# Weighted graph aggregation layer followed by a top-two mixture-of-experts feed-forward layer

A Trainium2 kernel in raw Bass, and a series of changes to it. Each change is traced through the code, then its result is given.

The kernel is written with one instruction stream per engine, and counting semaphores order the streams. Edges are sorted by matmuls with one-hot operands, GpSimd gathers node rows by indirect DMA, TensorE forms weighted sums in `bank[5]` and `bank[6]`, and VectorE adds them into `RA`. Meanwhile, and on through routing, SyncE stages each expert's weights, ScalarE writes their scaled fp16 high parts into `Wall`, and VectorE writes the fp16 remainders, counted by `w_hi` and `w_done`. After normalization and routing, each group of 128 expert slots is gathered, transposed, multiplied by W1 in `up`, passed through Gelu, multiplied by W2 in `down` and scaled by its gate in `y_rows`. Two buffers per stage after the gather let consecutive slot tiles overlap, with `h_split`, `down_mm`, `y_out` and `y_free` guarding their reuse.

## The inputs

The reference program's inputs, by name, type and shape:

~~~text
x: float32 [3125, 256]
src: int32 [50000]
dst: int32 [50000]
edge_weight: float32 [50000]
L0_gnn_W1: float32 [256, 256]
L0_gnn_b1: float32 [256]
L0_gnn_W2: float32 [256, 256]
L0_gnn_b2: float32 [256]
L0_gnn_eps: float32 [1]
L0_gnn_offset: float32 [256]
L0_gnn_scale: float32 [256]
L0_ffn_Wr: float32 [256, 8]
L0_ffn_br: float32 [8]
L0_ffn_ln_g: float32 [8, 256]
L0_ffn_ln_b: float32 [8, 256]
L0_ffn_W1: float32 [8, 256, 1024]
L0_ffn_b1: float32 [8, 1024]
L0_ffn_W2: float32 [8, 1024, 256]
L0_ffn_b2: float32 [8, 256]
~~~

## The kernel

This version passes the check below. Parts that the changes do not touch are left out, as marked.

~~~python
from contextlib import ExitStack
import numpy as np
import concourse.bass as bass
from concourse import mybir
ALU = mybir.AluOpType
ACT = mybir.ActivationFunctionType
AX_X = mybir.AxisListType.X
F32 = mybir.dt.float32
F16 = mybir.dt.float16
BF16 = mybir.dt.bfloat16
I32 = mybir.dt.int32
U32 = mybir.dt.uint32
P = 128
def moe_gnn_program(nc, x, src, dst, edge_weight, gW1, gb1, gW2, gb2, geps, goffset, gscale,
                    Wr, br, ln_g, ln_b, W1, b1, W2, b2, out):
    N, D = x.shape
    E = src.shape[0]
    NE, _, H = W1.shape
    KC, HC = D // P, H // P
    NT = (N + P - 1) // P
    LAST = N - (NT - 1) * P
    NB = NT
    U = 8
    HALF = U // 2
    EC_FULL = (E + P - 1) // P
    EC = (EC_FULL + U - 1) // U * U
# ... lines 27 to 32 left out
    COLS, SLOTS, CSTART = (C0, C1), (S0, S1), (0, C0)
    CMAX, SMAX = max(COLS), max(SLOTS)
    KTOP = 2
    LN_EPS, GNN_EPS = 1e-5, 1e-10
    RC = KTOP * NT
    FT = (N * KTOP + NE * (P - 1)) // P
    XR = 4
    FT += -FT % XR
    WSCALE = 32.0
    WE = 2 * KC * H
    assert WE == 2 * HC * D
    PREP2 = (S1 // U - 1 - 2 * NE) // 2
    G = 5
    assert NT % G == 0 and 0 < PREP2 < NE
    xl_d = nc.dram_tensor("xl_d", (N, D), F32, kind="Internal").ap()
    xn_d = nc.dram_tensor("xn_d", (N + P, D), F32, kind="Internal").ap()
    sum_d = nc.dram_tensor("sum_d", (N + P, D), F32, kind="Internal").ap()
    biasrow_d = nc.dram_tensor("biasrow_d", (3, (NE + 1) * D), BF16, kind="Internal").ap()
    with ExitStack() as ctx:
        def sb(name, shape, dt):
            return ctx.enter_context(nc.sbuf_tensor(name, shape, dt))
        def sem(name):
            return ctx.enter_context(nc.semaphore(name))
        bank = [ctx.enter_context(nc.psum_tensor(f"bank{i}", [P, 512], F32)) for i in range(8)]
        Wall = sb("Wall", [P, 2 * NE * WE], F16)
        RA = sb("RA", [P, NT * D], F32)
        RB = sb("RB", [P, NT * D], F32)
        gbuf = sb("gbuf", [P, U, D], F32)
        stage = sb("stage", [P, KC * H], F32)
        W2BASE = NE * WE
        def f32view(t, at, n):
            return t[:, 2 * at:2 * (at + n)].bitcast(F32)
        w2f = W2BASE // 2
        x_in = f32view(Wall, w2f, NT * D).rearrange("p (t d) -> p t d", d=D)
        xl = f32view(Wall, w2f + NT * D, NT * D).rearrange("p (t d) -> p t d", d=D)
        acc = RA[:, :].rearrange("p (t d) -> p t d", d=D)
        h2, xn = acc, acc
        x1 = RB[:, :].rearrange("p (t d) -> p t d", d=D)
        NBC = NB * CMAX
        e_oh = Wall[:, 0:NBC]
        e_cum = Wall[:, NBC:2 * NBC]
        e_pos = Wall[:, 2 * NBC:4 * NBC].bitcast(F32)
        e_oh1 = Wall[:, 4 * NBC:5 * NBC]
        PAY = 5
        epay = RB[:, 0:EC * PAY].rearrange("p (c k) -> p c k", k=PAY)
        e16 = RB[:, 0:EC * PAY].bitcast(F16).rearrange("p (c k two) -> p c k two", k=PAY, two=2)
        eb16 = RB[:, 0:EC * PAY].bitcast(BF16).rearrange("p (c k two) -> p c k two", k=PAY, two=2)
        nwords, wwords = e16[:, :, 2, :], eb16[:, :, 3, :]
        at = EC * PAY
        SR = U
        WT_ON_DVE = (3, 7)
        HI_ON_POOL = (0, 2, 4, 6)
        lo_hot = RB[:, at:at + SR * P // 2].bitcast(F16).rearrange("p (s n) -> p s n", s=SR)
        at += SR * P // 2
        lo_node = RB[:, at:at + SR * P].rearrange("p (s n) -> p s n", s=SR)
# ... lines 88 to 91 left out
        at += SR * P // 2
        hi16 = RB[:, at:at + SR * SMAX // 2].bitcast(F16).rearrange("p (s n) -> p s n", s=SR)
        at += SR * SMAX // 2
        assert at <= NT * D
        rec_i, rec_f = [], []
        at = w2f + 2 * NT * D
        for c in range(2):
            rec_i.append(f32view(Wall, at, SLOTS[c]).bitcast(I32))
            at += SLOTS[c]
            rec_f.append(f32view(Wall, at, 2 * SLOTS[c]).rearrange("p (c k) -> p c k", k=2))
            at += 2 * SLOTS[c]
        assert w2f + PREP2 * WE // 2 <= w2f + 2 * NT * D
        gw1 = f32view(Wall, at, KC * D).rearrange("p (c n) -> p c n", c=KC)
        gw2 = f32view(Wall, at + KC * D, KC * D).rearrange("p (c n) -> p c n", c=KC)
        at += 2 * KC * D
        gb2_rows = f32view(Wall, at, D // 2).bitcast(BF16)[0:3, :]
        gsc_bc, gof_bc = (f32view(Wall, at + k * D, D) for k in range(1, 3))
        assert at + 3 * D <= NE * WE
        xs = [RA[:, q * D:(q + 1) * D] for q in range(XR)]
        at = XR * D
        xhi, xlo, hhi, hlo, h32, ysb = [], [], [], [], [], []
        for q in range(2):
            for lst, n in ((xhi, D // 2), (xlo, D // 2), (hhi, H // 2), (hlo, H // 2)):
                lst.append(RA[:, at:at + n].bitcast(F16))
                at += n
            h32.append(RA[:, at:at + H])
            at += H
            ysb.append(RA[:, at:at + D])
            at += D
        assert at <= NT * D
        aggT, h1T, xT = ([stage[:, (2 * k + q) * D:(2 * k + q + 1) * D] for q in range(2)] for k in range(3))
        ident = sb("ident", [P, P], F32)
        ones = sb("ones", [P, P], F32)
        above = sb("above", [P, P], F32)
        upto = sb("upto", [32, 32], F32)
        iota_i = RA[:, 0:256].bitcast(I32)
        iota_f = sb("iota_f", [P, P], F32)
        iota_h = sb("iota_h", [P, 256], F16)
        tile_at = sb("tile_at", [P, NT], F32)
        part_i = sb("part_i", [P, 1], F32)
        zero_h = sb("zero_h", [P, 256], F16)
        one_h = sb("one_h", [P, 1], F16)
        one_b = sb("one_b", [3, P], BF16)
        Sw = sb("Sw", [P, 4, P], F32)
        pay_slot = sb("pay_slot", [P, 2, HALF, PAY], F32)
        idx_slot = sb("idx_slot", [P, U], I32)
        rec_slot = sb("rec_slot", [P, 2, HALF, 2], F32)
        blk_tab = [sb(f"blk_tab{c}", [1, SLOTS[c] // HALF], I32) for c in range(2)]
        exp_tab = sb("exp_tab", [1, FT // XR], I32)
        exp_row = sb("exp_row", [1, FT + XR + FT // XR], F32)
        biasT = sb("biasT", [P, P], F32)
        b1T = sb("b1T", [P, NE * HC], F32)
        BC = (NE + 1) * D // P
        b2raw = sb("b2raw", [P, BC], F32)
        b2parts = sb("b2parts", [P, 3, BC], BF16)
        b2rows = gbuf[0:3, U // 2:, :].rearrange("p a d -> p (a d)").bitcast(BF16)
        spare = sb("spare", [P, 1], F32)
        slot_tok = sb("slot_tok", [P, FT], I32)
        slot_gate = sb("slot_gate", [P, FT], F32)
        eps1 = sb("eps1", [P, 1], F32)
        Wr_sb = sb("Wr_sb", [P, KC, NE], F32)
# ... lines 153 to 165 left out
        at += 68
        past = small[0:32, at:at + P].bitcast(F16)
        blk_row = stage[0:1, 1600:1600 + SMAX]
        assert at + P <= 4 * P
        gate = sb("gate", [P, 2, NT], F32)
        rows_in = stage[:, 0:P]
        ei = [stage[:, (k + 1) * 400:(k + 1) * 400 + EC].bitcast(I32) for k in range(3)]
        e_src, e_dst, e_tmp = ei
        ew = gbuf[:, 0:2, :].rearrange("p a d -> p (a d)")[:, 0:EC]
        blk_h = gbuf[:, 2:4, :].rearrange("p a d -> p (a d)")[:, 0:EC // 2].bitcast(F16)
        pos_i = gbuf[:, 6:8, :].rearrange("p a d -> p (a d)")[:, 0:CMAX].bitcast(I32)
        pos_j = gbuf[:, 6:8, :].rearrange("p a d -> p (a d)")[:, CMAX:2 * CMAX].bitcast(I32)
        rt = gbuf[:, :, :].rearrange("p a d -> p (a d)")
        def rslice(k, n):
            return rt[:, 200 * k:200 * k + n]
        lg = rslice(0, NT * NE).rearrange("p (t e) -> p t e", e=NE)
        eq = rslice(1, NT * NE).rearrange("p (t e) -> p t e", e=NE)
        cand = rslice(2, NT * NE).rearrange("p (t e) -> p t e", e=NE)
        topv = rslice(3, 2 * NT).rearrange("p (k t) -> p k t", k=2)
        topi = rslice(4, 2 * NT).rearrange("p (k t) -> p k t", k=2)
        r_ok = rslice(5, NT)
        r_e = rslice(6, NT)
        r_oh = rt[:, 1400:1400 + NE * RC // 2].bitcast(F16)
        r_cum = rt[:, 1600:1600 + NE * RC // 2].bitcast(F16)
        r_pos = rt[:, 0:NE * RC]
        pos_f = rslice(2, RC)
        pos_hi, pos_lo, node_no = (rt[:, 450 + 50 * k:450 + 50 * k + RC] for k in range(3))
        pos_n = rslice(3, RC).bitcast(I32)
        slot_lo = RB[:, :].rearrange("p (c n) -> p c n", n=P)
        slot_hi = RA[:, 0:RC * 2 * FT].rearrange("p (c k n) -> p c k n", k=2, n=FT)
        SCH = RC // 5
        edges_in = sem("edges_in")
        x_loaded = sem("x_loaded")
        sums_done = sem("sums_done")
        stats_done = sem("stats_done")
        var_ready = sem("var_ready")
        root_done = sem("root_done")
        x1_done = sem("x1_done")
        hhi_done = sem("hhi_done")
        g_scaled = sem("g_scaled")
        small_in = sem("small_in")
        const_done = sem("const_done")
        dve_step = sem("dve_step")
        act_step = sem("act_step")
        pool_step = sem("pool_step")
        xl_scaled = sem("xl_scaled")
        xl_done = sem("xl_done")
# ... lines 213 to 240 left out
        staged = sem("staged")
        w_hi = sem("w_hi")
        w_done = sem("w_done")
        b1_mm = sem("b1_mm")
# ... lines 245 to 263 left out
        slot_lo_built = sem("slot_lo_built")
        slot_hi_built = sem("slot_hi_built")
        slot_gate_built = sem("slot_gate_built")
        slots_mm = sem("slots_mm")
        slots_ready = sem("slots_ready")
        b2_in = sem("b2_in")
        b2_ready = sem("b2_ready")
        xs_in = [sem(f"xs_in{q}") for q in range(XR)]
        ft_mm = sem("ft_mm")
        fx_hi = sem("fx_hi")
        fx_split = sem("fx_split")
        up_mm = sem("up_mm")
        gelu_done = sem("gelu_done")
        h_split = sem("h_split")
        down_mm = sem("down_mm")
        y_out = sem("y_out")
        y_free = sem("y_free")
        y_added = [sem(f"y_added{q}") for q in range(2)]
        out_done = sem("out_done")
        block = ctx.enter_context(nc.Block())
        FULL = (NT - 1) * P
        STORES = 16 * 2 * (NT // G + 1)
        @block.sync
        def _(sp):
            pcols = EC_FULL
            rows = E // pcols
            rest = E - rows * pcols
            sp.wait_ge(const_done, 1)
            for a, t in ((src, e_src), (dst, e_dst), (edge_weight, ew)):
                sp.dma_start(t[0:rows, 0:pcols], a[0:rows * pcols].rearrange("(p c) -> p c", c=pcols)
                             ).then_inc(edges_in, 16)
# ... lines 295 to 329 left out
            with sp.Fori(0, PREP2) as e:
                sp.wait_ge(w_done, 4 * e + 2)
                sp.dma_start(stage[:, :].rearrange("p (a c h) -> p a c h", a=1, c=KC),
                             w1_v[:, bass.ds(e, 1), :, :]).then_inc(staged, 16)
                sp.wait_ge(w_done, 4 * e + 4)
                sp.dma_start(stage[:, :].rearrange("p (a c d) -> p a c d", a=1, c=HC),
                             w2_v[:, bass.ds(e, 1), :, :]).then_inc(staged, 16)
            with sp.Fori(PREP2, NE) as e:
                sp.wait_ge(w_done, 2 * e + 2 * PREP2 + 2)
                sp.dma_start(stage[:, :].rearrange("p (a c h) -> p a c h", a=1, c=KC),
                             w1_v[:, bass.ds(e, 1), :, :]).then_inc(staged, 16)
            sp.wait_ge(recs_taken, 2)
            sp.dma_start(x1[:, 0:NT - 1, :], x[0:FULL, :].rearrange("(t p) d -> p t d", p=P)).then_inc(x_again, 16)
# ... lines 343 to 354 left out
            with sp.Fori(0, NE - PREP2) as e:
                sp.wait_ge(w_done, 2 + 2 * NE + 2 * PREP2 + 2 * e)
                sp.dma_start(stage[:, :].rearrange("p (a c d) -> p a c d", a=1, c=HC),
                             w2_v[:, bass.ds(e + PREP2, 1), :, :]).then_inc(staged, 16)
            sp.wait_ge(slot_hi_built, RC // SCH)
            sp.dma_start(b2rows, biasrow_d[:, 0:NE * D]).then_inc(b2_in, 16)
            for q in range(2):
                sp.wait_ge(y_added[q], 16 * (FT // 2))
# ... lines 363 to 365 left out
        def _(pool):
            steps = [0]
            def link(ins):
                steps[0] += 1
                ins.then_inc(pool_step, 1)
                pool.wait_ge(pool_step, steps[0])
# ... lines 372 to 417 left out
            def gathers(tiles, before):
                with pool.Fori(0, tiles // U) as i:
                    for j in range(U):
                        if j % 2 == 0:
                            pool.wait_ge(idx_ready, before // 2 + 4 * i + j // 2 + 1)
                        pool.wait_ge(agg_mm, before + U * i + j + 1)
                        pool.sem_inc(slot_claimed, 1)
                        pool.indirect_dma_start(
                            out=gbuf[:, j, :], out_offset=None, in_=xl_d,
                            in_offset=bass.IndirectOffsetOnAxis(ap=idx_slot[:, j:j + 1].bitcast(U32), axis=0),
                        ).then_inc(gathered[j], 16)
# ... lines 429 to 447 left out
            def node_rows(t):
                return bass.IndirectOffsetOnAxis(ap=slot_tok[:, t:t + 1].bitcast(U32), axis=0)
            def gather(t):
                pool.indirect_dma_start(out=xs[t % XR], out_offset=None, in_=xn_d, in_offset=node_rows(t)
                                        ).then_inc(xs_in[t % XR], 16)
            for t in range(XR):
                gather(t)
            for t in range(FT):
                if t + XR < FT:
                    pool.wait_ge(ft_mm, 2 + t + 1)
                    gather(t + XR)
                pool.wait_ge(y_out, 2 + t + 1)
                if t:
                    pool.wait_ge(y_added[(t - 1) % 2], 16 * ((t - 1) // 2 + 1))
# ... lines 462 to 465 left out
        def _(pe):
# ... lines 467 to 474 left out
            def prefixes(nth, B, S):
                pe.wait_ge(counts_ready, nth)
                mm(misc[:, 0:B], above[:, :], cnt[:, 0:B], start=True, stop=True)
                mm(misc[:, 32:32 + B], ones[:, :], cnt[:, 0:B], start=True, stop=True)
                mm(misc[0:B, 64:65], cnt[:, 0:B], ones[:, 0:1], start=True, stop=True).then_inc(counts_mm, 1)
                pe.wait_ge(room_ready, nth)
                mm(misc[0:B, 96:97], upto[0:B, 0:B], room_f[0:B, 32:33], start=True, stop=True).then_inc(ends_mm, 1)
                pe.wait_ge(past_ready, nth)
                mm(misc[0:1, 128:128 + S], one_h32[0:B, :], past[0:B, 0:S], start=True, stop=True).then_inc(table_mm, 1)
            one_h32 = one_h[0:32, :]
            prefixes(1, NB, S0)
# ... lines 486 to 489 left out
            def clear(S):
                for k in range(5):
                    mm(bank[k][:, 0:S], zero_h[:, 0:P], zero_h[:, 0:S], start=True, stop=False, skip_group_check=True)
            def sort_step(c, S, s, hi=0):
                pe.wait_ge(sort_built, c + 1)
                pe.wait_ge(words_built, c + 1)
                if S == S0 and s in HI_ON_POOL:
                    pe.wait_ge(hi_built, hi + 1)
                node = lo_node[:, s, :].bitcast(F16).rearrange("p (n two) -> p n two", two=2)
                wt = lo_wt[:, s, :].bitcast(BF16).rearrange("p (n two) -> p n two", two=2)
                for k, left in enumerate((node[:, :, 1], node[:, :, 0], wt[:, :, 1], wt[:, :, 0], lo_rest[:, s, :])):
                    m = mm(bank[k][:, 0:S], left, hi16[:, s, 0:S], start=False, stop=False, skip_group_check=True)
                m.then_inc(sort_mm, 1)
            def agg_step(g, gi, j):
                pe.wait_ge(sw_built, g + 1)
                pe.wait_ge(agg_added, g + 1)
                pe.wait_ge(gathered[j], gi)
                mm(bank[5 + j % 2][:, 0:D], Sw[:, j % 4, :], gbuf[:, j, :], start=True, stop=True).then_inc(agg_mm, 1)
            clear(S0)
            with pe.Fori(0, C0 // U) as i:
# ... lines 510 to 517 left out
            def eight(i):
                for j in range(U):
                    agg_step(S0 + U * i + j, 16 * (S0 // U + i + 1), j)
            def ln_b_product(e, a, load):
                pe.wait_ge(staged, 16 * (load + 1))
                pe.wait_ge(w_done, 2 * load + a + 2)
                for hc in range(HC // 2):
                    for kc in range(KC):
                        w = kc * H + (HC // 2 * a + hc) * P
                        m = mm(misc[:, hc:hc + 1], stage[:, w:w + P],
                               biasT[:, bass.ds(80 + KC * e + kc, 1)], start=kc == 0, stop=kc == KC - 1)
                m.then_inc(b1_mm, 1)
# ... lines 530 to 542 left out
            for n in range(-2, NT + 2 * G + 3):
# ... lines 544 to 569 left out
                if 0 <= t < NT:
# ... lines 571 to 574 left out
                    for kc in range(KC):
                        m = mm(bank[4][:, 0:D], h1T[t % 2][:, kc * P:kc * P + P], gw2[:, kc, :],
                               start=False, stop=kc == KC - 1)
                    m.then_inc(h2_mm, 1)
                t = n - 2 * G - 3
                if 0 <= t < NT:
                    pe.wait_ge(r_out, t + 1)
                    for kc in range(KC):
                        m = mm(misc[:, t * NE:(t + 1) * NE], xT[t % 2][:, kc * P:kc * P + P], Wr_sb[:, kc, :],
                               start=kc == 0, stop=kc == KC - 1)
                    m.then_inc(lg_mm, 1)
            prefixes(3, NE, FT)
            for c in range(RC):
                if c % 2 == 0:
                    pe.wait_ge(slot_lo_built, c // 2 + 1)
                if c % SCH == 0:
                    pe.wait_ge(slot_hi_built, c // SCH + 1)
                    pe.wait_ge(slot_gate_built, c // SCH + 1)
                m = mm(bank[0][:, 0:2 * FT], slot_lo[:, c, :], slot_hi[:, c, :, :].rearrange("p k n -> p (k n)"),
                       start=c == 0, stop=c == RC - 1)
            m.then_inc(slots_mm, 1)
            def turn(t, q, n):
                pe.wait_ge(xs_in[q], 16 * n)
                pe.wait_ge(fx_split, t + 1)
                for kc in range(KC):
                    m = nc.tensor.transpose(bank[6 + q % 2][:, kc * P:kc * P + P], xs[q][:, kc * P:kc * P + P], ident[:, :])
                m.then_inc(ft_mm, 1)
            def experts(group):
                word = pe.value_load(exp_tab[0:1, bass.ds(group, 1)], min_val=0, max_val=NE ** (XR + 1) - 1)
                return [(word // NE ** k) % NE for k in range(XR + 1)]
            def up(t, q, ex):
                e = pe.snap(ex * WE)
                pe.wait_ge(fx_split, 2 + t + 1)
                for hb in range(2):
                    pe.wait_ge(gelu_done, 2 * t + hb + 1)
                    for hc in range(HC // 2 * hb, HC // 2 * (hb + 1)):
                        o = bank[2 * q + hb][:, (hc % 4) * P:(hc % 4) * P + P]
                        for kc in range(KC):
                            w = [Wall[:, bass.ds(e + (part * KC + kc) * H + hc * P, P)] for part in range(2)]
                            xh, xo = xhi[q][:, kc * P:kc * P + P], xlo[q][:, kc * P:kc * P + P]
                            mm(o, w[0], xh, start=kc == 0, stop=False)
                            mm(o, w[0], xo, start=False, stop=False)
                            m = mm(o, w[1], xh, start=False, stop=kc == KC - 1)
                    m.then_inc(up_mm, 1)
            def down(t, q, ex):
                ew2 = pe.snap(ex * WE + W2BASE)
                eb = pe.snap(ex * D)
                pe.wait_ge(y_out, t + 1)
                mm(bank[4 + q][:, 0:D], one_b[:, :], b2rows[:, bass.ds(eb, D)], start=True, stop=False)
                pe.wait_ge(h_split, 2 + t + 1)
                for hc in range(HC):
                    w = [Wall[:, bass.ds(ew2 + part * HC * D + hc * D, D)] for part in range(2)]
                    hh, hl = hhi[q][:, hc * P:hc * P + P], hlo[q][:, hc * P:hc * P + P]
                    mm(bank[4 + q][:, 0:D], hh, w[0], start=False, stop=False)
                    mm(bank[4 + q][:, 0:D], hh, w[1], start=False, stop=False)
                    m = mm(bank[4 + q][:, 0:D], hl, w[0], start=False, stop=hc == HC - 1)
                m.then_inc(down_mm, 1)
            turn(0, 0, 1)
            turn(1, 1, 1)
            up(0, 0, experts(0)[0])
            pe.wait_ge(w_done, 2 + 4 * NE)
            pe.wait_ge(b2_in, 80)
            with pe.Fori(0, FT // XR - 1) as i:
                ex = experts(i)
                for q in range(XR):
                    turn(XR * i + q + 2, (q + 2) % XR, i + 1 + (q + 2) // XR)
                    up(XR * i + q + 1, (q + 1) % 2, ex[q + 1])
                    down(XR * i + q, q % 2, ex[q])
            ex = experts(FT // XR - 1)
            for q in range(XR):
                t = FT - XR + q
# ... lines 646 to 651 left out
        def _(act):
            steps = [0]
            def link(ins):
                steps[0] += 1
                ins.then_inc(act_step, 1)
                act.wait_ge(act_step, steps[0])
            act.nop().then_inc(gelu_done, 4)
            def root(nth, lo, hi):
                act.wait_ge(var_ready, nth)
                act.activation(rstd[:, lo:hi], lnt[:, 2, lo:hi], ACT.Sqrt).then_inc(root_done, 1)
            act.wait_ge(x_loaded, 32)
            for t in range(NT):
                act.activation(xl[:, t, :], x_in[:, t, :], ACT.Copy, accum_out=mean1[:, t:t + 1]).then_inc(sums_done, 1)
            act.wait_ge(sums_done, NT)
            link(act.activation(nmr[:, :], mean1[:, :], ACT.Copy, scale=-1.0 / D))
            for t in range(NT):
                act.activation(xl[:, t, :], x_in[:, t, :], ACT.Square, bias=nmr[:, t:t + 1],
# ... lines 669 to 671 left out
            act.wait_ge(small_in, 112)
            act.activation(eps1[:, :], eps1[:, :], ACT.Copy, bias=1.0).then_inc(eps_ready, 1)
            with act.Fori(0, NT // G) as g:
                for k in range(G):
                    t = G * g + k
                    act.activation(xl[:, bass.ds(t, 1), :], x_in[:, bass.ds(t, 1), :], ACT.Identity,
                                   bias=nmr[:, bass.ds(t, 1)], scale=rstd[:, bass.ds(t, 1)]).then_inc(xl_done, 1)
            act.wait_ge(bias_mm, 1)
            act.activation(biasT[:, :], bank[7][:, 0:P], ACT.Copy).then_inc(bias_mm, 1)
            def pay(col, h):
                act.activation(pay_slot[:, h, :, :].rearrange("p c k -> p (c k)"),
                               epay.rearrange("p c k -> p (c k)")[:, bass.ds(col * PAY, HALF * PAY)], ACT.Copy).then_inc(pay_ready, 1)
            def idx(c, col, j):
                act.activation(idx_slot[:, j:j + 2], rec_i[c][:, bass.ds(col, 2)], ACT.Copy).then_inc(idx_ready, 1)
            def rec(c, col, h):
                act.activation(rec_slot[:, h, :, :].rearrange("p c k -> p (c k)"),
                               rec_f[c].rearrange("p c k -> p (c k)")[:, bass.ds(col * 2, HALF * 2)], ACT.Copy).then_inc(rec_ready, 1)
            def pay_next(col, h, hi=None):
                act.wait_ge(sort_built, col + HALF)
                act.wait_ge(words_built, col + HALF)
                if hi is not None:
                    act.wait_ge(hi_built, hi)
                pay(col + U, h)
            def idx_next(c, col, gi, j):
                act.wait_ge(gathered[j], gi)
                act.wait_ge(gathered[j + 1], gi)
                idx(c, col + j + U, j)
            def rec_next(c, tile, col, h):
                act.wait_ge(sw_built, tile + HALF)
                rec(c, col + U, h)
            def words(col, s, chunk):
                h, jj = s // HALF, s % HALF
                act.wait_ge(hot_built, col + 1)
                last = act.activation(lo_node[:, s, :], lo_hot[:, s, :], ACT.Copy, scale=pay_slot[:, h, jj, 2:3])
                if chunk:
                    last = act.activation(lo_rest[:, s, :], lo_hot[:, s, :], ACT.Copy, scale=pay_slot[:, h, jj, 4:5])
                if chunk or s not in WT_ON_DVE:
                    last = act.activation(lo_wt[:, s, :], lo_hot[:, s, :], ACT.Copy, scale=pay_slot[:, h, jj, 3:4])
                last.then_inc(words_built, 1)
            act.wait_ge(payload_set, 1)
            pay(0, 0)
# ... lines 713 to 751 left out
                    words(EC - U + j, j, 1)
            act.wait_ge(recs_taken, 2)
            for j in range(0, U, 2):
                act.wait_ge(gathered[j], 16 * (S0 // U))
                act.wait_ge(gathered[j + 1], 16 * (S0 // U))
                idx(1, j, j)
            for h in range(2):
                act.wait_ge(sw_built, S0 - U + HALF * (h + 1))
                rec(1, HALF * h, h)
            def w1_high(e, a, load):
                act.wait_ge(staged, 16 * (load + 1))
                act.activation(Wall[:, bass.ds(e * WE + a * H, H)], stage[:, a * H:(a + 1) * H], ACT.Copy,
                               scale=biasT[:, bass.ds(64 + KC * e + a, 1)]).then_inc(w_hi, 1)
            def w2_high(e, a, load):
                act.wait_ge(staged, 16 * (load + 1))
                act.activation(Wall[:, bass.ds(W2BASE + e * WE + a * H, H)], stage[:, a * H:(a + 1) * H],
                               ACT.Copy, scale=WSCALE).then_inc(w_hi, 1)
            def rec_step(i):
                for h in range(2):
                    for j in range(HALF * h, HALF * (h + 1), 2):
                        idx_next(1, U * i, 16 * (S0 // U + i + 1), j)
                    rec_next(1, S0 + U * i + HALF * h, U * i + HALF * h, h)
            act.wait_ge(g_scaled, 1)
            with act.Fori(0, PREP2) as e:
                for a in range(4):
                    rec_step(4 * e + a)
                    if a < 2:
                        w1_high(e, a, 2 * e)
                    else:
                        w2_high(e, a - 2, 2 * e + 1)
            with act.Fori(PREP2, NE) as e:
                for a in range(2):
# ... lines 784 to 789 left out
            for n in range(-2, NT + 2 * G + 3):
                t = n + 2
                if 0 <= t < NT:
                    act.wait_ge(t_mm, t + 1)
                    if t >= 2:
                        act.wait_ge(h1_mm, t - 1)
                    act.activation(aggT[t % 2], bank[t % 2][:, 0:D], ACT.Copy).then_inc(t_out, 1)
                t = n - 2 * G - 3
                if 0 <= t < NT:
                    act.wait_ge(r_mm, t + 1)
                    if t >= 2:
                        act.wait_ge(lg_mm, t - 1)
                    act.activation(xT[t % 2], bank[5 + t % 2][:, 0:D], ACT.Copy).then_inc(r_out, 1)
                t = n + 1
                if 0 <= t < NT:
# ... lines 805 to 834 left out
            def x_high(t, q):
                act.wait_ge(ft_mm, 2 + t + 1)
                act.wait_ge(up_mm, 2 * t + 2)
                act.activation(xhi[q], bank[6 + q][:, 0:D], ACT.Copy).then_inc(fx_hi, 1)
            def expert_word(group):
                return act.value_load(exp_tab[0:1, bass.ds(group, 1)], min_val=0, max_val=NE ** (XR + 1) - 1)
            def gelu(t, q, word, k):
                e = act.snap((word // NE ** k) % NE * HC)
                act.wait_ge(h_split, t + 1)
                for hb in range(2):
                    act.wait_ge(up_mm, 4 + 2 * t + hb + 1)
                    for hc in range(HC // 2 * hb, HC // 2 * (hb + 1)):
                        m = act.activation(h32[q][:, hc * P:hc * P + P], bank[2 * q + hb][:, (hc % 4) * P:(hc % 4) * P + P],
                                           ACT.Gelu, bias=b1T[:, bass.ds(e + hc, 1)], scale=1.0 / WSCALE)
                    m.then_inc(gelu_done, 1)
# ... lines 850 to 863 left out
        def _(dve):
            steps = [0]
            def link(ins):
                steps[0] += 1
                ins.then_inc(dve_step, 1)
                dve.wait_ge(dve_step, steps[0])
            dve.nop().then_inc(agg_added, 2)
            dve.nop().then_inc(fx_split, 2)
            dve.nop().then_inc(h_split, 2)
            dve.nop().then_inc(y_out, 2)
            dve.nop().then_inc(y_free, 2)
            dve.nop().then_inc(w_done, 2)
# ... lines 876 to 946 left out
            def moments(lo, hi):
                m0, v0, m1, v1 = (stats[:, lo:hi, k] for k in (1, 2, 4, 5))
                mean, dev, var = (lnt[:, k, lo:hi] for k in range(3))
                link(dve.tensor_tensor(mean, m0, m1, ALU.add))
                link(dve.tensor_tensor(dev, m0, m1, ALU.subtract))
                link(dve.tensor_tensor(var, v0, v1, ALU.add))
                link(dve.scalar_tensor_tensor(out=dev, in0=dev, scalar=0.25, in1=dev, op0=ALU.mult, op1=ALU.mult))
                link(dve.scalar_tensor_tensor(out=var, in0=var, scalar=1.0 / D, in1=dev, op0=ALU.mult, op1=ALU.add))
            def refine(r_, v_, tmp):
                link(dve.reciprocal(r_, r_))
                link(dve.tensor_tensor(tmp, r_, r_, ALU.mult))
                link(dve.scalar_tensor_tensor(out=tmp, in0=tmp, scalar=-0.5, in1=v_, op0=ALU.mult, op1=ALU.mult))
                link(dve.scalar_tensor_tensor(out=r_, in0=tmp, scalar=1.5, in1=r_, op0=ALU.add, op1=ALU.mult))
            def coefficients(nth, lo, hi):
                dve.wait_ge(root_done, nth)
                refine(rstd[:, lo:hi], lnt[:, 2, lo:hi], lnt[:, 1, lo:hi])
                link(dve.scalar_tensor_tensor(out=nmr[:, lo:hi], in0=lnt[:, 0, lo:hi], scalar=-0.5, in1=rstd[:, lo:hi],
                                              op0=ALU.mult, op1=ALU.mult))
# ... lines 965 to 979 left out
            def sort_build(c, h, jj, s, chunk):
                dve.wait_ge(sort_mm, c + 1)
                p_ = [pay_slot[:, h, jj, k:k + 1] for k in range(PAY)]
                S = SLOTS[chunk]
                last = dve.tensor_scalar(lo_hot[:, s, :], iota_h[:, 0:P], p_[0], None, ALU.is_equal)
                last.then_inc(hot_built, 1)
                if chunk == 0:
                    last = dve.tensor_scalar(lo_rest[:, s, :], iota_h[:, 0:P], p_[0], p_[4], ALU.is_equal, ALU.mult)
                    if s in WT_ON_DVE:
                        last = dve.tensor_scalar(lo_wt[:, s, :], iota_h[:, 0:P], p_[0], p_[3], ALU.is_equal, ALU.mult)
                if chunk or s not in HI_ON_POOL:
                    last = dve.tensor_scalar(hi16[:, s, 0:S], iota_h[:, 0:S], p_[1], None, ALU.is_equal)
                last.then_inc(sort_built, 1)
            def records(c):
                S = SLOTS[c]
# ... lines 995 to 1018 left out
            def sw_build(g, j):
                dve.wait_ge(agg_mm, g + 5)
                r = rec_slot[:, j // HALF, j % HALF, :]
                dve.tensor_scalar(Sw[:, j % 4, :], iota_f[:, 0:P], r[:, 0:1], r[:, 1:2], ALU.is_equal, ALU.mult).then_inc(sw_built, 1)
            def blocks_of(c, group):
                word = dve.value_load(blk_tab[c][0:1, bass.ds(group, 1)], min_val=0, max_val=NB ** HALF - 1)
                return [(word // NB ** k) % NB for k in range(HALF)]
            def agg_add(g, b, j):
                dve.wait_ge(agg_mm, U + g + 1)
                dve.wait_ge(agg_added, 2 + g)
                a = RA[:, bass.ds(b * D, D)]
                dve.tensor_tensor(a, a, bank[5 + j % 2][:, 0:D], ALU.add).then_inc(agg_added, 1)
            def agg_steps(i, before, c, sorting, last):
                for j in range(U):
                    if j % HALF == 0:
                        blk = blocks_of(c, 2 * i + j // HALF)
                        if sorting and not (last and j):
                            dve.wait_ge(pay_ready, C0 // HALF + 2 * i + j // HALF + 2)
                        if not (last and j):
                            dve.wait_ge(rec_ready, before // HALF + 2 * i + j // HALF + 2)
                    if sorting and not (last and j >= HALF):
                        ahead = (j + HALF) % U
                        sort_build(C0 + U * i + j + HALF, ahead // HALF, ahead % HALF, ahead, 1)
                    agg_add(before + U * i + j, blk[j % HALF], j)
                    if not (last and j >= HALF):
                        sw_build(before + U * i + j + HALF, (j + HALF) % U)
            def first_built(before):
                dve.wait_ge(rec_ready, before // HALF + 1)
                for j in range(HALF):
                    sw_build(before + j, j)
            first_built(0)
            with dve.Fori(0, C1 // U - 1) as i:
                agg_steps(i, 0, 0, True, False)
            agg_steps(C1 // U - 1, 0, 0, True, True)
            records(1)
            def w1_low(e, a, n):
                dve.wait_ge(w_hi, n + 1)
                dve.scalar_tensor_tensor(out=Wall[:, bass.ds(e * WE + (KC + a) * H, H)],
                                         in0=stage[:, a * H:(a + 1) * H], scalar=biasT[:, bass.ds(64 + KC * e + a, 1)],
                                         in1=Wall[:, bass.ds(e * WE + a * H, H)],
                                         op0=ALU.mult, op1=ALU.subtract)
                dve.wait_ge(b1_mm, 2 * e + a + 1)
                at = e * HC + a * (HC // 2)
                dve.tensor_tensor(b1T[:, bass.ds(at, HC // 2)], biasT[:, bass.ds(at, HC // 2)],
                                  bank[7][:, 0:HC // 2], ALU.add).then_inc(w_done, 1)
            def w2_low(e, a, n):
                dve.wait_ge(w_hi, n + 1)
                dve.scalar_tensor_tensor(out=Wall[:, bass.ds(W2BASE + e * WE + (2 + a) * H, H)],
                                         in0=stage[:, a * H:(a + 1) * H], scalar=WSCALE,
                                         in1=Wall[:, bass.ds(W2BASE + e * WE + a * H, H)],
                                         op0=ALU.mult, op1=ALU.subtract).then_inc(w_done, 1)
            dve.wait_ge(bias_mm, 2)
            link(dve.tensor_scalar(biasT[:, 64:80], biasT[:, 64:80], WSCALE, None, ALU.mult))
            dve.nop().then_inc(g_scaled, 1)
            first_built(S0)
            with dve.Fori(0, PREP2) as e:
                for a in range(4):
                    agg_steps(4 * e + a, S0, 1, False, False)
                    if a < 2:
                        w1_low(e, a, 4 * e + a)
                    else:
                        w2_low(e, a - 2, 4 * e + a)
            with dve.Fori(PREP2, NE) as e:
                for a in range(2):
                    agg_steps(2 * e + 2 * PREP2 + a, S0, 1, False, False)
                    w1_low(e, a, 2 * e + 2 * PREP2 + a)
            if S1 // U - 1 > 2 * (NE + PREP2):
                with dve.Fori(2 * (NE + PREP2), S1 // U - 1) as i:
                    agg_steps(i, S0, 1, False, False)
            agg_steps(S1 // U - 1, S0, 1, False, True)
            dve.wait_ge(mlp_in, 80)
            nstat = 0
            def row_stats(rows, t):
                dve.bn_stats(stats[:, t, :], rows[:, t, :]).then_inc(stats_done, 1)
# ... lines 1093 to 1189 left out
            dve.wait_ge(slots_mm, 1)
            link(dve.tensor_scalar(slot_gate[:, :], bank[0][:, 0:FT], 0.5, spare[:, 0:1], ALU.is_lt, ALU.mult))
            link(dve.scalar_tensor_tensor(out=slot_tok[:, :], in0=bank[0][:, 0:FT], scalar=-1.0, in1=slot_gate[:, :],
                                          op0=ALU.add, op1=ALU.add))
            link(dve.tensor_scalar(slot_gate[:, :], bank[0][:, FT:2 * FT], 1.0 / WSCALE, None, ALU.mult))
            dve.nop().then_inc(slots_ready, 1)
            for a in range(2):
                w2_low(NE - 1, a, 2 * (2 * NE - 1) + a)
            def x_low(t, q):
                dve.wait_ge(fx_hi, t + 1)
                dve.wait_ge(up_mm, 2 * t + 2)
                dve.tensor_tensor(xlo[q], bank[6 + q][:, 0:D], xhi[q], ALU.subtract).then_inc(fx_split, 1)
            def h_parts(t, q):
                dve.wait_ge(gelu_done, 4 + 2 * t + 2)
                dve.wait_ge(down_mm, t + 1)
                dve.tensor_copy(hhi[q], h32[q]).then_inc(hhi_done, 1)
                dve.wait_ge(hhi_done, t + 1)
                dve.tensor_tensor(hlo[q], h32[q], hhi[q], ALU.subtract).then_inc(h_split, 1)
            def y_rows(t, q):
                dve.wait_ge(down_mm, 2 + t + 1)
                dve.wait_ge(y_free, t + 1)
                dve.tensor_scalar(ysb[q], bank[4 + q][:, 0:D], slot_gate[:, bass.ds(t, 1)], None, ALU.mult).then_inc(y_out, 1)
            x_low(0, 0)
            x_low(1, 1)
            h_parts(0, 0)
            with dve.Fori(0, FT // 2 - 1) as i:
                for q in range(2):
                    x_low(2 * i + q + 2, q)
                    h_parts(2 * i + q + 1, 1 - q)
                    y_rows(2 * i + q, q)
            h_parts(FT - 1, 1)
            y_rows(FT - 2, 0)
            y_rows(FT - 1, 1)
_OUT = ((3125, 256), "float32")
def kernel(**inputs):
    import concourse.bacc as _bacc
    from concourse.bass_utils import run_bass_kernel_spmd as _run
    nc = _bacc.Bacc("TRN2", target_bir_lowering=False, num_devices=1,
                    dynamic_dma_scratch_size=20480)
    arrays, args = {}, []
    for name, a in inputs.items():
        a = np.ascontiguousarray(a)
        arrays[f"in_{name}"] = a
        args.append(nc.dram_tensor(f"in_{name}", a.shape, mybir.dt.from_np(a.dtype), kind="ExternalInput").ap())
    out = nc.dram_tensor("out_dram", _OUT[0], F32, kind="ExternalOutput").ap()
    moe_gnn_program(nc, *args, out)
    r = _run(nc, [arrays], core_ids=[0])
    return r.results[0]["out_dram"]
~~~

## The check

Each version is built for the chip and then run in the instruction-level simulator with its race detector on. The run must end, and the outputs must be finite and agree with the reference within bounds. A version can fail by a data race (a PSUM bank conflict among them), a semaphore race, a deadlock, NaN or inf, wrong values, a read of memory that it has not written, or a refusal by the build. The simulator fills memory that was never written with NaN and refuses most reads of bytes that still belong to an earlier tile.

## Change 1, to the kernel above

This one passes the check and is taken as given; a later change starts from it.

~~~diff
--- before.py
+++ after.py
@@ -62,6 +62,9 @@
         W2BASE = NE * WE
         def f32view(t, at, n):
             return t[:, 2 * at:2 * (at + n)].bitcast(F32)
+        def w2_part(e, a, part):
+            pieces = Wall[:, bass.ds(W2BASE + e * WE + a * 2 * H, 2 * H)].rearrange("p (c two d) -> p c two d", two=2, d=D)
+            return pieces[:, :, part, :]
         w2f = W2BASE // 2
         x_in = f32view(Wall, w2f, NT * D).rearrange("p (t d) -> p t d", d=D)
         xl = f32view(Wall, w2f + NT * D, NT * D).rearrange("p (t d) -> p t d", d=D)
@@ -119,6 +122,8 @@
             ysb.append(RA[:, at:at + D])
             at += D
         assert at <= NT * D
+        def w2_staged(a):
+            return stage[:, a * H:(a + 1) * H].rearrange("p (c d) -> p c d", d=D)
         aggT, h1T, xT = ([stage[:, (2 * k + q) * D:(2 * k + q + 1) * D] for q in range(2)] for k in range(3))
         ident = sb("ident", [P, P], F32)
         ones = sb("ones", [P, P], F32)
@@ -276,6 +281,7 @@
         gelu_done = sem("gelu_done")
         h_split = sem("h_split")
         down_mm = sem("down_mm")
+        y_half = sem("y_half")
         y_out = sem("y_out")
         y_free = sem("y_free")
         y_added = [sem(f"y_added{q}") for q in range(2)]
@@ -620,14 +626,18 @@
                 ew2 = pe.snap(ex * WE + W2BASE)
                 eb = pe.snap(ex * D)
                 pe.wait_ge(y_out, t + 1)
-                mm(bank[4 + q][:, 0:D], one_b[:, :], b2rows[:, bass.ds(eb, D)], start=True, stop=False)
                 pe.wait_ge(h_split, 2 + t + 1)
                 for hc in range(HC):
-                    w = [Wall[:, bass.ds(ew2 + part * HC * D + hc * D, D)] for part in range(2)]
+                    w = Wall[:, bass.ds(ew2 + hc * 2 * D, 2 * D)]
                     hh, hl = hhi[q][:, hc * P:hc * P + P], hlo[q][:, hc * P:hc * P + P]
-                    mm(bank[4 + q][:, 0:D], hh, w[0], start=False, stop=False)
-                    mm(bank[4 + q][:, 0:D], hh, w[1], start=False, stop=False)
-                    m = mm(bank[4 + q][:, 0:D], hl, w[0], start=False, stop=hc == HC - 1)
+                    m = mm(bank[4 + q][:, 0:2 * D], hh, w, start=hc == 0, stop=hc == HC - 1)
+                    if hc < HC - 1:
+                        mm(bank[4 + q][:, 0:D], hl, Wall[:, bass.ds(ew2 + hc * 2 * D, D)], start=False, stop=False)
+                    if hc == HC - 2:
+                        last = hlo[q][:, (HC - 1) * P:HC * P]
+                        mm(bank[4 + q][:, 0:D], last, Wall[:, bass.ds(ew2 + (HC - 1) * 2 * D, D)], start=False, stop=False)
+                    if hc == 0:
+                        mm(bank[4 + q][:, 0:D], one_b[:, :], b2rows[:, bass.ds(eb, D)], start=False, stop=False)
                 m.then_inc(down_mm, 1)
             turn(0, 0, 1)
             turn(1, 1, 1)
@@ -764,8 +774,7 @@
                                scale=biasT[:, bass.ds(64 + KC * e + a, 1)]).then_inc(w_hi, 1)
             def w2_high(e, a, load):
                 act.wait_ge(staged, 16 * (load + 1))
-                act.activation(Wall[:, bass.ds(W2BASE + e * WE + a * H, H)], stage[:, a * H:(a + 1) * H],
-                               ACT.Copy, scale=WSCALE).then_inc(w_hi, 1)
+                act.activation(w2_part(e, a, 0), w2_staged(a), ACT.Copy, scale=WSCALE).then_inc(w_hi, 1)
             def rec_step(i):
                 for h in range(2):
                     for j in range(HALF * h, HALF * (h + 1), 2):
@@ -1063,9 +1072,7 @@
                                   bank[7][:, 0:HC // 2], ALU.add).then_inc(w_done, 1)
             def w2_low(e, a, n):
                 dve.wait_ge(w_hi, n + 1)
-                dve.scalar_tensor_tensor(out=Wall[:, bass.ds(W2BASE + e * WE + (2 + a) * H, H)],
-                                         in0=stage[:, a * H:(a + 1) * H], scalar=WSCALE,
-                                         in1=Wall[:, bass.ds(W2BASE + e * WE + a * H, H)],
+                dve.scalar_tensor_tensor(out=w2_part(e, a, 1), in0=w2_staged(a), scalar=WSCALE, in1=w2_part(e, a, 0),
                                          op0=ALU.mult, op1=ALU.subtract).then_inc(w_done, 1)
             dve.wait_ge(bias_mm, 2)
             link(dve.tensor_scalar(biasT[:, 64:80], biasT[:, 64:80], WSCALE, None, ALU.mult))
~~~

## Change 2, on top of change 1

~~~diff
--- before.py
+++ after.py
@@ -1215,7 +1215,11 @@
             def y_rows(t, q):
                 dve.wait_ge(down_mm, 2 + t + 1)
                 dve.wait_ge(y_free, t + 1)
-                dve.tensor_scalar(ysb[q], bank[4 + q][:, 0:D], slot_gate[:, bass.ds(t, 1)], None, ALU.mult).then_inc(y_out, 1)
+                g = slot_gate[:, bass.ds(t, 1)]
+                dve.tensor_scalar(ysb[q], bank[4 + q][:, D:2 * D], g, None, ALU.mult).then_inc(y_half, 1)
+                dve.wait_ge(y_half, t + 1)
+                dve.scalar_tensor_tensor(out=ysb[q], in0=bank[4 + q][:, 0:D], scalar=g, in1=ysb[q],
+                                         op0=ALU.mult, op1=ALU.add).then_inc(y_out, 1)
             x_low(0, 0)
             x_low(1, 1)
             h_parts(0, 0)
~~~

The change makes `y_rows` scale columns `D:2 * D` of `bank[4 + q]` into `ysb[q]`, wait on `y_half`, and then add the scaled columns `0:D` in place. Two things are to be checked: whether the wait on `y_half` orders the second instruction after the first for every tile, and whether `y_out` reaches `down` only after both reads of `bank[4 + q]` are complete.

Each call of `y_rows` issues one `tensor_scalar` that adds 1 to `y_half`, then `dve.wait_ge(y_half, t + 1)`. The loop of `FT // 2 - 1` trips covers tiles 0 to FT - 3 in ascending order, and the two closing calls cover FT - 2 and FT - 1. With one increment per call, a count of t + 1 includes the increment of call t itself, posted when its instruction completes. The second instruction therefore reads a finished `ysb[q]` on every tile.

In `y_rows` only the `scalar_tensor_tensor` raises `y_out`, and it starts after the wait on the first read, so its completion covers both reads. `y_out` begins at 2, and `down` waits for t + 1, which means t - 1 finished calls: tiles 0 to t - 2. Tile t - 2 is the previous user of `bank[4 + q]`, so no matmul overwrites columns under a reader.

Both ranges are filled: the `hh` matmuls write `0:2 * D`, opening with `start=hc == 0`, and the `hl` and bias matmuls add into `0:D`. Adding the scaled halves gives the full output row.

Verdict: it passes the check.

Result: the version passed the check.

## Change 3, on top of change 2

~~~diff
--- before.py
+++ after.py
@@ -774,7 +774,8 @@
                                scale=biasT[:, bass.ds(64 + KC * e + a, 1)]).then_inc(w_hi, 1)
             def w2_high(e, a, load):
                 act.wait_ge(staged, 16 * (load + 1))
-                act.activation(w2_part(e, a, 0), w2_staged(a), ACT.Copy, scale=WSCALE).then_inc(w_hi, 1)
+                act.activation(Wall[:, bass.ds(W2BASE + e * WE + a * H, H)], stage[:, a * H:(a + 1) * H],
+                               ACT.Copy, scale=WSCALE).then_inc(w_hi, 1)
             def rec_step(i):
                 for h in range(2):
                     for j in range(HALF * h, HALF * (h + 1), 2):
~~~

The change makes `w2_high` write the scaled fp16 weights to a contiguous range of `Wall`, in place of the view `w2_part(e, a, 0)`. Two things are to be checked: whether `w2_part(e, a, 0)`, which `w2_low` reads as `in1`, holds the high parts of the weights in `w2_staged(a)`, and whether `down` finds each chunk's high part at `ew2 + hc * 2 * D`.

`w2_high(0, 0)` now fills columns 0:H from `W2BASE`. `w2_part(0, 0, 0)` takes the first 256 of each 512-column piece and spans 2 * H, so half of its pieces begin at H or beyond, past that write. `w2_high(0, 1)` would fill them, but it stands behind `rec_step(3)`, whose second `rec_next` waits for `sw_built` at S0 + 32. Before `w2_low(0, 0)`, VectorE has built tiles up to S0 + 27, a count of S0 + 28; the missing four belong to `agg_steps` with i = 3, issued after it.

Those columns lie in `x_in`, fp32 data that starts at `W2BASE` with one row tile per 512 fp16 columns. Half of the fp16 words are low mantissa bits, and one pattern in 32 has all five exponent bits set. `w2_low(0, 0)` therefore reads NaN from `Wall` as `in1`.

`down` fares no better: chunk 1's high part is written at column 256, not at 512, and the low part of chunk 0 then overwrites it. That fault is met later, because `down` follows `pe.wait_ge(w_done, 2 + 4 * NE)`.

Verdict: it produces NaN or inf.

Result: the version produced NaN or inf.

~~~text
NonfiniteError: Wall has 1011 nan elements, 0.771331787109375%
~~~

## Change 4, on top of change 2

~~~diff
--- before.py
+++ after.py
@@ -626,18 +626,14 @@
                 ew2 = pe.snap(ex * WE + W2BASE)
                 eb = pe.snap(ex * D)
                 pe.wait_ge(y_out, t + 1)
+                mm(bank[4 + q][:, 0:D], one_b[:, :], b2rows[:, bass.ds(eb, D)], start=True, stop=False)
                 pe.wait_ge(h_split, 2 + t + 1)
                 for hc in range(HC):
-                    w = Wall[:, bass.ds(ew2 + hc * 2 * D, 2 * D)]
+                    w = [Wall[:, bass.ds(ew2 + part * HC * D + hc * D, D)] for part in range(2)]
                     hh, hl = hhi[q][:, hc * P:hc * P + P], hlo[q][:, hc * P:hc * P + P]
-                    m = mm(bank[4 + q][:, 0:2 * D], hh, w, start=hc == 0, stop=hc == HC - 1)
-                    if hc < HC - 1:
-                        mm(bank[4 + q][:, 0:D], hl, Wall[:, bass.ds(ew2 + hc * 2 * D, D)], start=False, stop=False)
-                    if hc == HC - 2:
-                        last = hlo[q][:, (HC - 1) * P:HC * P]
-                        mm(bank[4 + q][:, 0:D], last, Wall[:, bass.ds(ew2 + (HC - 1) * 2 * D, D)], start=False, stop=False)
-                    if hc == 0:
-                        mm(bank[4 + q][:, 0:D], one_b[:, :], b2rows[:, bass.ds(eb, D)], start=False, stop=False)
+                    mm(bank[4 + q][:, 0:D], hh, w[0], start=False, stop=False)
+                    mm(bank[4 + q][:, 0:D], hh, w[1], start=False, stop=False)
+                    m = mm(bank[4 + q][:, 0:D], hl, w[0], start=False, stop=hc == HC - 1)
                 m.then_inc(down_mm, 1)
             turn(0, 0, 1)
             turn(1, 1, 1)
~~~

The change makes `down` issue the bias matmul first and then three matmuls per hidden chunk, all into `bank[4 + q][:, 0:D]`, taking weights at `ew2 + part * HC * D + hc * D`. Two things are to be checked: whether those offsets select the parts that `w2_high` and `w2_low` stored there, and whether columns `D:2 * D`, which `y_rows` reads, hold a sum for the current tile.

`w2_high` and `w2_low` store through `w2_part`, so from `ew2` chunk hc has its high part at hc * 512 and its low part at hc * 512 + 256. The new `w` takes part 0 at hc * 256 and part 1 at (HC + hc) * 256. For hc = 1, part 0 starts at 256, which is the low part of chunk 0. The weights are mismatched, but they are stored finite values, so this fault shows only when outputs are compared.

The bias matmul opens the group with `start=True`, and it and all three matmuls per chunk write `bank[4 + q][:, 0:D]`, columns 0:256. By the PSUM page of the Trainium skill, the start flag clears status bits over the bank and writes no data outside the output. The sorting matmuls on `bank[4]` cover `0:S`, with S at most the 256 columns of `zero_h`, and the matmuls counted by `h2_mm` cover `0:D`.

`y_rows(0, 0)` first reads `bank[4 + q][:, D:2 * D]`, columns 256:512 of `bank[4]`, which none of these matmuls writes. The read of unwritten PSUM comes before any output row exists to compare.

Verdict: it reads memory that it has not written, or goes out of bounds.

Result: the version read memory that it had not written, or went out of bounds.

~~~text
RuntimeError: Attempt to read data for psum tensor bank4 (id: 5) accessed memory that's uninitialized
~~~
